# A change to a kernel

A Trainium2 kernel in Tile for eight cores. Each change is traced through the code before it is run; then its result is given, and at the end why.

## The reference

~~~python
import numpy as np
import jax
import jax.numpy as jnp
def _softmax(x, axis=-1):
    return jax.nn.softmax(x, axis=axis)
def _gelu(x):
    return jax.nn.gelu(x, approximate=True)
def _silu(x):
    return jax.nn.silu(x)
def _sigmoid(x):
    return jax.nn.sigmoid(x)
def _layernorm(x, axis=-1, eps=1e-05):
    m = jnp.mean(x, axis=axis, keepdims=True)
    v = jnp.var(x, axis=axis, keepdims=True)
    return (x - m) / jnp.sqrt(v + eps)
def _scatter_add(tgt, idx, src, axis=0):
    return tgt.at[idx].add(src)
def _segment_sum(src, seg, n):
    return jax.ops.segment_sum(src, seg, n)
kernel_name = 'mk_xattn_ffn_d1_seqx_r2_a7e938'
def setup_float32(seed: int=0):
    np.random.seed(seed)
    _w = jnp.asarray
    def _rec_inputs():
        import jax
        import jax.numpy as jnp
        _rk = jax.random.key(0)
        x = -0.0002928 + 1 * jax.random.normal(jax.random.fold_in(_rk, 1), (8, 1024, 512), jnp.float32)
        _lenS = 1024 - jax.random.randint(jax.random.fold_in(_rk, 7), (8,), 0, max(1, 1024 // 4) + 1, jnp.int32)
        _lenS2 = 64 - jax.random.randint(jax.random.fold_in(_rk, 8), (8,), 0, max(1, 64 // 4) + 1, jnp.int32)
        _ctx_1024P = jax.random.normal(jax.random.fold_in(_rk, 11), (8, 16, 512), jnp.float32)
        _ctx_1024c = jax.random.dirichlet(jax.random.fold_in(_rk, 511), 0.3 * jnp.ones((16,), jnp.float32), (8, 64))
        _ctx_1024t = jnp.einsum('bsk,bkd->bsd', _ctx_1024c, _ctx_1024P)
        _ctx_1024t = _ctx_1024t * jax.lax.rsqrt(jnp.mean(jnp.square(_ctx_1024t)) + 1e-12) * 0.953939
        ctx_1024 = 4.13588e-05 + 0.999923 * (_ctx_1024t + 0.3 * jax.random.normal(jax.random.fold_in(_rk, 611), (8, 64, 512), jnp.float32))
        return (x, ctx_1024)
    x, ctx_1024 = _rec_inputs()
    def _L0_xattn_setup():
        import jax, jax.numpy as jnp
        import numpy as np
        EMBED_DIM = 512
        NUM_HEADS = 16
        HEAD_DIM = EMBED_DIM // NUM_HEADS
        key = jax.random.key(0)
        ks = jax.random.split(key, 11)
        B, Q, K = (4, 512, 1024)
        s = 1.0 / np.sqrt(EMBED_DIM)
        return {'query': jax.random.normal(ks[0], (B, Q, EMBED_DIM), jnp.float32), 'key': jax.random.normal(ks[1], (B, K, EMBED_DIM), jnp.float32), 'value': jax.random.normal(ks[2], (B, K, EMBED_DIM), jnp.float32), 'Wq': jax.random.normal(ks[3], (EMBED_DIM, EMBED_DIM), jnp.float32) * s, 'bq': jnp.zeros((EMBED_DIM,), jnp.float32), 'Wk': jax.random.normal(ks[4], (EMBED_DIM, EMBED_DIM), jnp.float32) * s, 'bk': jnp.zeros((EMBED_DIM,), jnp.float32), 'Wv': jax.random.normal(ks[5], (EMBED_DIM, EMBED_DIM), jnp.float32) * s, 'bv': jnp.zeros((EMBED_DIM,), jnp.float32), 'Wo': jax.random.normal(ks[6], (EMBED_DIM, EMBED_DIM), jnp.float32) * s, 'bo': jnp.zeros((EMBED_DIM,), jnp.float32)}
    _L0_xattn_all = _L0_xattn_setup()
    _L0_xattn_in = {k: v for k, v in _L0_xattn_all.items() if k in ('Wq', 'bq', 'Wk', 'bk', 'Wv', 'bv', 'Wo', 'bo')}
    del _L0_xattn_all
    def _L0_ffn_setup():
        import jax, jax.numpy as jnp
        import numpy as np
        B, N, D = (4, 1024, 512)
        SPARSITY = 0.01
        key = jax.random.key(0)
        k1, k2, k3 = jax.random.split(key, 3)
        x = jax.random.normal(k1, (B, N, D), dtype=jnp.float32)
        spatial = jax.random.normal(k2, (D, D), dtype=jnp.float32) * 0.02
        freq = jnp.fft.fft(spatial, axis=-1)
        k = int(D * SPARSITY)
        mag = jnp.abs(freq)
        kth = jax.lax.top_k(mag, k)[0][:, -1:]
        w_sparse = jnp.where(mag >= kth, freq, 0.0 + 0j)
        bias = jax.random.normal(k3, (D,), dtype=jnp.float32) * 0.01
        return {'x': x, 'w_freq_real': jnp.real(w_sparse).astype(jnp.float32), 'w_freq_imag': jnp.imag(w_sparse).astype(jnp.float32), 'bias': bias}
    _L0_ffn_all = _L0_ffn_setup()
    _L0_ffn_in = {k: v for k, v in _L0_ffn_all.items() if k in ('w_freq_real', 'w_freq_imag', 'bias')}
    del _L0_ffn_all
    return {'x': x, 'ctx_1024': ctx_1024, 'L0_xattn_Wq': _L0_xattn_in['Wq'], 'L0_xattn_bq': _L0_xattn_in['bq'], 'L0_xattn_Wk': _L0_xattn_in['Wk'], 'L0_xattn_bk': _L0_xattn_in['bk'], 'L0_xattn_Wv': _L0_xattn_in['Wv'], 'L0_xattn_bv': _L0_xattn_in['bv'], 'L0_xattn_Wo': _L0_xattn_in['Wo'], 'L0_xattn_bo': _L0_xattn_in['bo'], 'L0_ffn_w_freq_real': _L0_ffn_in['w_freq_real'], 'L0_ffn_w_freq_imag': _L0_ffn_in['w_freq_imag'], 'L0_ffn_bias': _L0_ffn_in['bias']}
def reference_float32(x, ctx_1024, L0_xattn_Wq, L0_xattn_bq, L0_xattn_Wk, L0_xattn_bk, L0_xattn_Wv, L0_xattn_bv, L0_xattn_Wo, L0_xattn_bo, L0_ffn_w_freq_real, L0_ffn_w_freq_imag, L0_ffn_bias):
    import jax
    import jax.numpy as jnp
    def _L0_xattn_ref(query, key, value, Wq, bq, Wk, bk, Wv, bv, Wo, bo):
        import jax, jax.numpy as jnp
        import numpy as np
        EMBED_DIM = 512
        NUM_HEADS = 16
        HEAD_DIM = EMBED_DIM // NUM_HEADS
        B = query.shape[0]
        q = query @ Wq.T + bq
        k = key @ Wk.T + bk
        v = value @ Wv.T + bv
        q = q.reshape(B, -1, NUM_HEADS, HEAD_DIM)
        k = k.reshape(B, -1, NUM_HEADS, HEAD_DIM)
        v = v.reshape(B, -1, NUM_HEADS, HEAD_DIM)
        scores = jnp.einsum('bqhd,bkhd->bhqk', q, k) / np.sqrt(HEAD_DIM).astype(np.float32)
        probs = jax.nn.softmax(scores, axis=-1)
        out = jnp.einsum('bhqk,bkhd->bqhd', probs, v)
        out = out.reshape(B, -1, EMBED_DIM)
        return out @ Wo.T + bo
    def _L0_ffn_ref(x, w_freq_real, w_freq_imag, bias):
        import jax, jax.numpy as jnp
        import numpy as np
        B, N, D = (4, 1024, 512)
        SPARSITY = 0.01
        w = jax.lax.complex(w_freq_real, w_freq_imag)
        x_freq = jnp.fft.fft(x, axis=-1)
        y_freq = jnp.einsum('bnd,do->bno', x_freq, w)
        y = jnp.real(jnp.fft.ifft(y_freq, axis=-1))
        return y + bias
    x = x + _L0_xattn_ref(_layernorm(x, axis=-1), ctx_1024, ctx_1024, L0_xattn_Wq, L0_xattn_bq, L0_xattn_Wk, L0_xattn_bk, L0_xattn_Wv, L0_xattn_bv, L0_xattn_Wo, L0_xattn_bo)
    x = x + _L0_ffn_ref(_layernorm(x, axis=-1), L0_ffn_w_freq_real, L0_ffn_w_freq_imag, L0_ffn_bias)
    return x
_drawn_inputs = setup_float32
def setup_float32(seed=0):
    import zlib
    import numpy as np
    out = dict(_drawn_inputs(seed))
    spreads = {'L0_xattn_bq': (0.0, 0.394),
     'L0_xattn_bk': (0.0, 0.8),
     'L0_xattn_bv': (0.0, 0.1),
     'L0_xattn_bo': (0.0, 0.1)}
    factors = {'L0_ffn_bias': 8.0}
    for name, (base, spread) in spreads.items():
        noise = np.random.default_rng([zlib.crc32(name.encode()), seed]).standard_normal(out[name].shape)
        drawn = base * np.exp(spread * noise) if base else spread * noise
        out[name] = jnp.asarray(drawn.astype(out[name].dtype))
    for name, factor in factors.items():
        out[name] = (out[name] * factor).astype(out[name].dtype)
    return out
def setup_inputs():
    return {k: jnp.asarray(v).astype(jnp.bfloat16) for k, v in setup_float32(0).items()}
def reference(**inputs):
    out = reference_float32(**{k: v.astype(jnp.float32) for k, v in inputs.items()})
    return jax.tree.map(lambda v: v.astype(jnp.bfloat16), out)
~~~

## The kernel

This version passes the check below.

~~~python
import ml_dtypes
import numpy as np
from concourse import bass, mybir
from concourse.libnrt import ArmIdentity, get_fabric
BF = mybir.dt.bfloat16
F32 = mybir.dt.float32
ET = mybir.EngineType
AF = mybir.ActivationFunctionType
OP = mybir.AluOpType
D = 512
ISQ = 1.0 / float(np.sqrt(32.0))
WS = ("Wq", "Wk", "Wv", "Wo")
PE_COL = 1.0 / 1950
R_LO, R_HI = 1e-30, 1e20
XN_ENG = {"DVE": 0.33}
def input_shard_spec():
    return {"L0_xattn_" + k: (("core_a", "core_b"), "hbm") for k in WS}
def rank0_of(arm):
    base = arm.logical - arm.logical % 8
    for k in range(128):
        a = ArmIdentity(k, n=128)
        if a.logical == base:
            return a.pa
def dft_tables():
    n = np.arange(D)
    ang = 2.0 * np.pi * (np.outer(n, n) % D) / D
    c, s = np.cos(ang), np.sin(ang)
    c1, s1 = c.copy(), s.copy()
    c1[0], s1[0] = 0.0, 0.0
    f1 = np.zeros((8, 128, 4, 192))
    for r in range(8):
        rows = np.array([t * 128 + 16 * r + i for t in range(4) for i in range(16)])
        blk = np.concatenate([c1[:, rows], s1[:, rows], -c1[:, rows]], axis=1)
        f1[r] = blk.reshape(4, 128, 192).transpose(1, 0, 2)
    f2 = np.concatenate([c[:, 0:257], s[:, 1:256]], axis=1).reshape(4, 128, D).transpose(1, 0, 2) / D
    return f1.astype(ml_dtypes.bfloat16), f2.astype(ml_dtypes.bfloat16)
class Op:
    def __init__(self, name, engs, fn, deps=(), prio=0.0, ready=0.0, alloc=None, uses=()):
        self.name, self.engs, self.fn, self.prio, self.ready = name, engs, fn, prio, ready
        self.deps, self.alloc, self.uses = list(deps), alloc, list(uses)
CHUNKS = [(0, 1), (1, 1), (2, 2), (4, 1), (5, 1), (6, 1), (7, 1)]
ORDER = """
    warm0 wWk st0 wWq wWke:A wWqe:A wWv wWo warm1 wWve:D rs0 st1 wWoe:A xn0 bq bqe bW tWq tWk tWv ctx xT0 rs1 xn1
    st2 ctxe0 xT0e:A xT1 xT1e:D loads st3 ctxe1 q01 qe01:D rs2 q00 q11 q10 qe00:A k ke1 xn3 xT3 xT3e:A xn2 qe11:D
    qe10:D xT2 ke0 xb1 v s10 s00 ve1 xb2 s02 xT2e:A q20 ex00 s12 ve0 ex02 av0 nm0 q21 ex10 qe20:A s21 s20 qe21:D tWo
    ex12 ex21 ex20 xb4 av1 A0 A1 s23 aT0 aT0e:A nm1 aT1 aT1e:A A2 st4 A3 s22 tW Ae:A st5 wo1 st6 xb5 rs3 xn4 rs4
    ex23 M xT4 ex22 re1 rb1 x1T1 xn5 xb0 Me st7 xT5 xT4e:A xT5e:A wo0 rs5 x1T1e:A re0 av2 nm2 q31 qe31:D xn6 q30
    qe30:A xc0 q41 qe41:A q40 qe40:D av3 s32 ex32 xc1 aT2 rs6 aT2e:D s30 nm3 Mall ex30 f10 fi10 x1T0 s42 av4 nm4 s40
    wo2 xT6 rb0 x1T0e:D re2 ex42 aT4 aT4e:D ex40 xn7 f00 xT6e:A fi00 rb2 q50 xc2 av5 x1T2 q51 nm5 wo4 re4 xc4 qe50:A
    s50 aT5 x1T2e:A qe51:A ex50 s52 ex52 f20 fi20 xT7 aT5e:A av6 x1T4 wo5 xT7e:A x1T4e:A xb6 nm6 f40 re5 aT6 xc5 rb4
    fi40 aT6e:D rb5 q60 qe60:D aT3 q61 x1T5 x1T5e:A wo6 f50 qe61:A re6 aT3e:A x1T6 s62 xc6 ex62 xb7 fi50 s60 wo3
    ex60 rb6 x1T6e:D xb3 re3 av7 nm7 f60 fi60 x1T3 f6256 fi6256 x1T3e:A aT7 aT7e:D xc3 f30 rb3 fi30 wo7 re7 xc7 rb7
    x1T7+11 x1T7e:D f70+7 guard fi70 f7256 fi7256
"""
def kernel(tc, ins, outs):
    nc = tc.nc
    out = outs[0]
    x = ins["x"]
    ctx = ins["ctx_1024"]
    fab = get_fabric()
    f1_np, f2_np = dft_tables()
    ident_d = nc.inline_tensor(np.eye(128).astype(ml_dtypes.bfloat16), name="ident_c")
    f1_d = nc.inline_tensor(f1_np.reshape(8, 128, 768), name="f1_c")
    f2_d = nc.inline_tensor(f2_np.reshape(128, 2048), name="f2_c")
    pid = nc.partition_id([ET.SP])
    with (
        tc.sbuf_pool(name="const", bufs=1) as cp,
        tc.sbuf_pool(name="work", bufs=4) as wp,
        tc.sbuf_pool(name="slow", bufs=1) as zp,
        tc.psum_pool(name="psm", bufs=6) as psm,
        tc.psum_pool(name="psa", bufs=1) as psa,
    ):
        ident = cp.tile([128, 128], BF, name="ident")
        wn = {k: cp.tile([128, 256], BF, name=f"n{k}") for k in WS}
        ws = {k: cp.tile([128, 2, 128], BF, name=f"s{k}") for k in WS}
        ctxn = cp.tile([64, D], BF, name="ctxn")
        xp = [cp.tile([128, 1, D], BF, name=f"x{j}") for j in range(2)]
        xp += [cp.tile([128, 2, D], BF, name=f"xp{c}") for c in range(1, 4)]
        xt = [xp[0][:, 0, :], xp[1][:, 0, :]] + [xp[2 + c][:, u, :] for c in range(3) for u in range(2)]
        wr = cp.tile([128, 4, D], BF, name="wr")
        wi = cp.tile([128, 4, D], BF, name="wi")
        f1 = cp.tile([128, 4, 192], BF, name="f1")
        f2 = cp.tile([128, 4, D], BF, name="f2")
        brow = {k: cp.tile([1, D], BF, name="b" + k) for k in ("bq",)}
        bbc = {k: cp.tile([128, D], BF, name="b" + k) for k in ("bv", "bo", "fb")}
        def wload(eng, k):
            eng.dma_start(out=wn[k][:], in_=ins["L0_xattn_" + k][:, :])
        def xload(eng, i):
            n = 1 if i < 2 else 2
            j = i if i < 2 else 2 * (i - 1)
            eng.dma_start(out=xp[i][:], in_=x[bass.ds(pid, 1), j * 128:(j + n) * 128, :].rearrange("a (c p) i -> p (a c) i", p=128))
        def row(nm):
            return ins[nm][:].rearrange("(a n) -> a n", a=1)
        nc.scalar.dma_start(out=ident[:], in_=ident_d[:, :])
        wload(nc.scalar, "Wq")
        wload(nc.scalar, "Wk")
        wload(nc.gpsimd, "Wv")
        wload(nc.gpsimd, "Wo")
        for k in ("bq",):
            nc.gpsimd.dma_start(out=brow[k][:], in_=row("L0_xattn_" + k))
        xload(nc.sync, 0)
        xload(nc.sync, 1)
        nc.sync.dma_start(out=ctxn[:], in_=ctx[bass.ds(pid, 1), :, :].rearrange("a k d -> k (a d)"))
        xload(nc.sync, 2)
        def late_loads(e):
            def load(out, in_):
                d = nc.sync.dma_start(out=out, in_=in_)
                for k in WS:
                    tc.add_manual_dep(d.ins, evac[k].ins.name,
                                      mybir.DependencyInfo(mybir.DependencyClass.Sync, mybir.DependencyReason.DATA),
                                      reason="the weights go first")
            def fl(t, name):
                load(t[:], ins[name][:, :].rearrange("(c p) i -> p c i", p=128))
            def xl(i):
                j = 2 * (i - 1)
                load(xp[i][:], x[bass.ds(pid, 1), j * 128:(j + 2) * 128, :].rearrange("a (c p) i -> p (a c) i", p=128))
            load(bbc["bv"][:], row("L0_xattn_bv").to_broadcast([128, D]))
            load(f1[:].rearrange("p a b -> p (a b)"), f1_d[bass.ds(pid, 1), :, :].rearrange("a p f -> p (a f)"))
            fl(wr, "L0_ffn_w_freq_real")
            fl(wi, "L0_ffn_w_freq_imag")
            load(bbc["bo"][:], row("L0_xattn_bo").to_broadcast([128, D]))
            load(f2[:].rearrange("p a b -> p (a b)"), f2_d[:, :])
            xl(3)
            load(bbc["fb"][:], row("L0_ffn_bias").to_broadcast([128, D]))
            xl(4)
        nc.scalar.preload_act_table_set("natural_log_exp_and_others")
        eps = cp.tile([128, 1], F32, name="eps")
        nc.gpsimd.memset(eps[:], 1e-5)
        ones = cp.tile([1, 128], BF, name="ones")
        nc.gpsimd.memset(ones[:], 1.0)
        junk = cp.tile([128, D], BF, name="junk")
        warm = cp.tile([128, D], BF, name="warm")
        nc.vector.memset(warm[:], 0.0)
        kbd = cp.tile([128, 4, 2, 128], BF, name="kbd")
        nc.vector.memset(kbd[:], 0.0)
        vbd = cp.tile([128, 8, 66], BF, name="vbd")
        nc.vector.memset(vbd[:], 0.0)
        nc.vector.memset(vbd[0:64, :, 32:33], 1.0)
        nc.vector.memset(vbd[64:128, :, 65:66], 1.0)
        Mall = cp.tile([128, 4, D], BF, name="Mall")
        mine = cp.tile([64, D], BF, name="mine")
        stage = [cp.tile([128, D], BF, name=f"st{j}") for j in range(8)]
        land = cp.tile([128, 7, 8, D], BF, name="land")
        xb = [cp.tile([128, D], BF, name=f"xb{j}") for j in range(8)]
        wT = {k: cp.tile([128, 4, 2, 2, 128], BF, name="t" + k) for k in WS}
        ctxT = cp.tile([128, 4, 2, 64], BF, name="ctxT")
        bqc = cp.tile([128, 4], F32, name="bqc")
        AT = cp.tile([128, 4, 128], BF, name="AT")
        ps, sb, evac, pad = {}, {}, {}, {}
        ops = []
        def new(pool, key, shape, dt):
            if pool == "psa":
                ps[key] = psa.tile(shape, dt, name="psa_t")
                return ps[key]
            n = int(np.prod(shape[1:]))
            ap = psm.tile([128, D], F32, name="psm_t")[:]
            for _ in range(pad.get(key, 0)):
                nc.tensor.matmul(ap[:, 0:128], lhsT=warm[:, 0:128], rhs=warm[:, 0:128], start=True, stop=True)
            if dt == BF:
                ap = ap.bitcast(BF)
            ap = ap[0:shape[0], 0:n]
            if len(shape) == 3:
                ap = ap.rearrange("p (a b) -> p a b", a=shape[1])
            ps[key] = ap
            return ap
        def add(name, engs, cost, fn, deps=(), prio=0.0, ready=0.0, alloc=None, uses=()):
            if isinstance(engs, str):
                engs = {engs: cost}
            if alloc:
                alloc = (alloc, name)
                uses = [name] + list(uses)
            ops.append(Op(name, engs, fn, deps, prio, ready, alloc, uses))
        def move(e, o, i):
            return nc.vector.tensor_copy(o, i) if e == "DVE" else nc.scalar.copy(o, i)
        EVB = {"DVE": 0.34, "ACT": 0.48}
        def transpose_op(name, rows, dst, deps, prio, ready=0.0, cols=128):
            def pe(e):
                t = new("psm", name, [128, 4, cols], BF)
                for i, r in enumerate(rows()):
                    nc.tensor.transpose(t[:, i, :], r, ident[0:cols, 0:cols])
            add(name, "PE", cols * 4 * PE_COL, pe, list(deps) + (["warm1"] if name == "xT0" else []), prio, ready, alloc="psm")
            add(name + "e", EVB, 0, lambda e: move(e, dst(), ps[name][:]), [name], prio, uses=[name])
        def warm_pe(e, n=6):
            t = new("psm", "warm0", [128, D], F32) if n == 6 else ps["warm0"]
            for _ in range(n):
                nc.tensor.matmul(t, lhsT=warm[:, 0:128], rhs=warm[:], start=True, stop=True)
        add("warm0", "PE", 2.7, warm_pe, [], -20, 0.4, alloc="psm")
        add("warm1", "PE", 1.0, lambda e: warm_pe(e, 4), ["wWo", "warm0"], -20, uses=["warm0"])
        for w, k in enumerate(WS):
            def w_pe(e, k=k):
                t = new("psm", "w" + k, [128, 2, 128], BF)
                for i in range(2):
                    nc.tensor.transpose(t[:, i, :], wn[k][:, i * 128:(i + 1) * 128], ident[:])
            add("w" + k, "PE", 0.22, w_pe, ["warm0"], ready=(3.1, 3.3, 3.8, 4.4)[w], alloc="psm")
            add("w" + k + "e", {"DVE": .22, "ACT": .33}, 0,
                lambda e, k=k: evac.__setitem__(k, move(e, ws[k][:], ps["w" + k])), ["w" + k], uses=["w" + k])
        def w_bcast(e):
            with tc.collective(replica_groups=[list(range(8))], shared_outs=[wT[k][:] for k in WS], sems=4) as cc:
                incs = [cc.remote_dma_broadcast_einops(wT[k][:].rearrange("p a b t o -> p (a b) (t o)"),
                                                       ws[k][:].rearrange("p t o -> p (t o)"), remote_sem=cc.sems[n],
                                                       repeat="R p f -> S p R f") for n, k in enumerate(WS)]
                for n, k in enumerate(WS):
                    cc.wait_inc(cc.sems[n], incs[n], acquire=[wT[k][:]])
        add("bW", "POOL", 0.2, w_bcast, ["w" + k + "e" for k in WS])
        for n, k in enumerate(WS):
            add("t" + k, "DMA", 1.45 if n else 1.2, lambda e: None, ["t" + WS[n - 1] if n else "bW"])
        add("loads", "SP", 0.0, late_loads, ["w" + k + "e" for k in WS])
        add("tW", "POOL", 0.1, lambda e: None, ["tWo"])
        def ctx_pe(e):
            t = new("psm", "ctx", [128, 4, 64], BF)
            for i in range(4):
                nc.tensor.transpose(t[:, i, :], ctxn[:, i * 128:(i + 1) * 128], ident[0:64, 0:64])
        add("ctx", "PE", 0.22, ctx_pe, [], -8.4, 4.8, alloc="psm")
        add("ctxe0", {"ACT": .28}, 0, lambda e: move(e, ctxT[:, :, 0, :], ps["ctx"][:]), ["ctx"], -9, uses=["ctx"])
        add("ctxe1", {"ACT": .28}, 0, lambda e: move(e, ctxT[:, :, 1, :], ps["ctx"][:]), ["ctx"], -9, uses=["ctx"])
        def bq_pe(e):
            t = new("psm", "bq", [128, 4], F32)
            for i in range(4):
                nc.tensor.matmul(t[:, i:i + 1], lhsT=brow["bq"][:, i * 128:(i + 1) * 128], rhs=ones[:, 0:1],
                                 start=True, stop=True)
        add("bq", "PE", 0.18, bq_pe, [], -8.4, 4.8, alloc="psm")
        add("bqe", "DVE", 0.1, lambda e: nc.vector.tensor_copy(bqc[:], ps["bq"][:]), ["bq"], -9, uses=["bq"])
        def k_pe(e):
            t = new("psm", "k", [128, 4, 64], F32)
            for o in range(4):
                for i in range(4):
                    nc.tensor.matmul(t[:, o, :], lhsT=wT["Wk"][:, o, i // 2, i % 2, :], rhs=ctxT[:, i, 0, :],
                                     start=(i == 0), stop=(i == 3))
        def k_evac(hs):
            def fn(e):
                for h in hs:
                    dst = kbd[32 * h:32 * h + 32, :, h // 2, (h % 2) * 64:(h % 2) * 64 + 64]
                    src = ps["k"][32 * h:32 * h + 32, :, :]
                    if e == "ACT":
                        nc.scalar.mul(dst, src, ISQ)
                    else:
                        nc.vector.tensor_scalar(dst, src, ISQ, None, OP.mult)
            return fn
        add("k", "PE", 0.6, k_pe, ["ctxe0"] + ["tWk"], -7, alloc="psm")
        add("ke0", "DVE", 0.7, k_evac((0, 2)), ["k"], -7, uses=["k"])
        add("ke1", "ACT", 0.75, k_evac((1, 3)), ["k"], -7, uses=["k"])
        def v_pe(e):
            t = new("psm", "v", [128, D], F32)
            for i in range(4):
                nc.tensor.matmul(t[:], lhsT=ctxT[:, i, :, :].rearrange("p a k -> p (a k)"), rhs=wT["Wv"][:, :, i // 2, i % 2, :],
                                 start=(i == 0), stop=(i == 3))
        def v_evac(h):
            def half(t, p):
                return t[p].rearrange("p (u a d) -> p u a d", u=8, a=2)[:, :, h, :]
            p = slice(64 * h, 64 * h + 64)
            nc.vector.tensor_tensor(vbd[p, :, 33 * h:33 * h + 32], half(ps["v"], p), half(bbc["bv"], p), OP.add)
        add("v", "PE", 2048 * PE_COL, v_pe, ["ctxe0", "ctxe1"] + ["tWv"], 5, alloc="psm")
        for h in range(2):
            add(f"ve{h}", "DVE", 0.35, lambda e, h=h: v_evac(h), ["v"], 5, 11.5, uses=["v"])
        def spec1(k):
            def fn(e):
                if k == 0:
                    new("psm", "A0", [128, 4, 128], F32)
                for d in range(4):
                    nc.tensor.matmul(ps["A0"][:, k, :], lhsT=wr[:, d, k * 128:(k + 1) * 128], rhs=f1[:, d, 0:128],
                                     start=(d == 0), stop=False)
                for d in range(4):
                    nc.tensor.matmul(ps["A0"][:, k, :], lhsT=wi[:, d, k * 128:(k + 1) * 128], rhs=f1[:, d, 64:192],
                                     start=False, stop=(d == 3))
            return fn
        for k in range(4):
            add(f"A{k}", "PE", 1024 * PE_COL, spec1(k), [f"A{k - 1}"] if k else [], 6 + .1 * k, 15.1,
                alloc=None if k else "psm", uses=[] if not k else ["A0"])
        add("Ae", {"DVE": .6, "ACT": .48}, 0, lambda e: move(e, AT[:], ps["A0"][:]), ["A3"], 6, uses=["A0"])
        def spec2(e):
            t = new("psm", "M", [64, D], F32)
            for a, (lo, hi) in enumerate(((0, 257), (257, 512))):
                for k in range(4):
                    nc.tensor.matmul(t[:, lo:hi], lhsT=AT[:, k, a * 64:(a + 1) * 64], rhs=f2[:, k, lo:hi],
                                     start=(k == 0), stop=(k == 3))
        qs = cp.tile([64, 256], F32, name="qs")
        def spec_e(e):
            p = ps["M"]
            nc.vector.tensor_copy(qs[:, 0:255], p[:, 257:512])
            nc.vector.tensor_copy(mine[:, 0:257:256], p[:, 0:257:256])
            nc.vector.tensor_tensor(mine[:, 1:256], p[:, 1:256], qs[:, 0:255], OP.add)
            nc.vector.tensor_tensor(mine[:, 511:256:-1], p[:, 1:256], qs[:, 0:255], OP.subtract)
        def bcast(e):
            with tc.collective(replica_groups=[list(range(8))], shared_outs=[Mall[:]], sems=1) as cc:
                inc = cc.remote_dma_broadcast_einops(Mall[:], mine[:], remote_sem=cc.sems[0],
                                                     repeat="R (t i) c -> S (R i) t c",
                                                     sizes={"t": 4, "i": 16})
                cc.wait_inc(cc.sems[0], inc, acquire=[Mall[:]])
        add("M", "PE", 2048 * PE_COL, spec2, ["Ae"], 6, 16.9, alloc="psm")
        add("Me", "DVE", 1.12, spec_e, ["M"], 6, uses=["M"])
        add("Mall", "POOL", 3.2, bcast, ["Me"], 6)
        XREADY = (3.5, 4.3, 5.5, 5.5, 17.6, 17.6, 19.0, 19.0)
        T = 4.7
        CH = list(CHUNKS)
        chunk_of = {j0 + u: (c, u) for c, (j0, n) in enumerate(CH) for u in range(n)}
        def st1(e, c, u, j):
            st = wp.tile([128, 6], F32, name="st")
            nc.vector.bn_stats(st[:], xt[j])
            nc.vector.bn_aggr(sb["mv", c][:, u, :], st[:])
        def rs1(e, c, lo, hi):
            rs = sb["rs", c][:, lo:hi, :]
            nc.scalar.activation(rs, sb["mv", c][:, lo:hi, 1:2], AF.Ln, bias=eps[:])
            nc.scalar.activation(rs, rs, AF.Exp, scale=-0.5)
        def xn(e, c, u, j):
            sb["xn", j] = wp.tile([128, D], BF, name="xn")
            eng = nc.vector if e == "DVE" else nc.gpsimd
            eng.tensor_scalar(sb["xn", j][:], xt[j], sb["mv", c][:, u, 0:1], sb["rs", c][:, u, :],
                              OP.subtract, OP.mult)
        def xb_f(e, j):
            nc.gpsimd.tensor_tensor(xb[j][:], xt[j], bbc["bo"][:], OP.add)
        def q_pe(e, c, n, h):
            t = new("psm", f"q{c}{h}", [128, 2, n], F32)
            for a in range(2):
                o = 2 * h + a
                for i in range(4):
                    nc.tensor.matmul(t[:, a, :], lhsT=wT["Wq"][:, o, i // 2, i % 2, :],
                                     rhs=sb["xT", c][:, i, :], start=(i == 0), stop=(i == 3))
        def q_ev(e, c, n, h):
            t, d = ps[f"q{c}{h}"], sb["qT", c][:, 2 * h:2 * h + 2, :]
            if e == "DVE":
                nc.vector.tensor_tensor(d, t, bqc[:, 2 * h:2 * h + 2].unsqueeze(2).to_broadcast([128, 2, n]), OP.add)
            else:
                for a in range(2):
                    nc.scalar.activation(d[:, a, :], t[:, a, :], AF.Identity, bias=bqc[:, 2 * h + a:2 * h + a + 1])
        def s_pe(e, c, n, o, w):
            t = new("psm", f"s{c}{o}", [128, 2 * w, n], F32)
            for a in range(2 * w):
                nc.tensor.matmul(t[:, a, :], lhsT=kbd[:, o + a // 2, a % 2, :], rhs=sb["qT", c][:, o + a // 2, :],
                                 start=True, stop=True)
        def s_ex(e, c, o, w):
            nc.scalar.activation(sb["ex", c][:, 2 * o:2 * o + 2 * w, :], ps[f"s{c}{o}"], AF.Exp)
        for c, (j0, nt) in enumerate(CH):
            b, n = j0 * T, nt * 128
            bl, bq_ = (-7, -7.6) if c == 0 else (b, b)
            sb["mv", c] = cp.tile([128, nt, 2], F32, name=f"mv{c}")
            sb["rs", c] = cp.tile([128, nt, 1], F32, name=f"rs{c}")
            sb["xT", c] = cp.tile([128, 4, n], BF, name=f"xT{c}")
            sb["qT", c] = cp.tile([128, 4, n], BF, name=f"qT{c}")
            sb["ex", c] = cp.tile([128, 8, n], BF, name=f"ex{c}")
            for u in range(nt):
                j = j0 + u
                add(f"st{j}", "DVE", 0.8, lambda e, c=c, u=u, j=j: st1(e, c, u, j), ["xn1"] if j > 1 else [], bl - 3, XREADY[j])
                add(f"xn{j}", XN_ENG, 0, lambda e, c=c, u=u, j=j: xn(e, c, u, j), [f"rs{c}"], bl - 2.5)
                add(f"xb{j}", "POOL", 1.35, lambda e, j=j: xb_f(e, j), [], b + 8, max(XREADY[j], 15.6))
                transpose_op(f"xT{j}",
                             lambda j=j: [sb["xn", j][:, i * 128:(i + 1) * 128] for i in range(4)],
                             lambda c=c, u=u: sb["xT", c][:, :, u * 128:u * 128 + 128], [f"xn{j}"], bl - 1.5)
            add(f"rs{c}", "ACT", 0.43, lambda e, c=c, nt=nt: rs1(e, c, 0, nt), [f"st{j0 + u}" for u in range(nt)])
            for h in range(2):
                add(f"q{c}{h}", "PE", 8 * n * PE_COL, lambda e, c=c, n=n, h=h: q_pe(e, c, n, h),
                    [f"xT{j0 + u}e" for u in range(nt)] + ["tWq"], bq_ + h, alloc="psm")
                add(f"qe{c}{h}", {"DVE": .06 + .27 * nt, "ACT": .4 + .16 * nt}, 0,
                    lambda e, c=c, n=n, h=h: q_ev(e, c, n, h), [f"q{c}{h}", "bqe"], bq_ + h, uses=[f"q{c}{h}"])
            w = 2 // nt
            for o in range(0, 4, w):
                add(f"s{c}{o}", "PE", 2 * w * n * PE_COL, lambda e, c=c, n=n, o=o, w=w: s_pe(e, c, n, o, w),
                    [f"qe{c}{o // 2}", "ke0", "ke1"], b + 1 + o * .5, alloc="psm")
                add(f"ex{c}{o}", "ACT", 0.48, lambda e, c=c, o=o, w=w: s_ex(e, c, o, w),
                    [f"s{c}{o}"], b + 1 + o * .5, uses=[f"s{c}{o}"])
        def av(e, j):
            t = new("psa", f"av{j}", [128, 2, 512], F32)
            c, o = chunk_of[j][0], chunk_of[j][1] * 128
            for u in range(8):
                nc.tensor.matmul(t[:, u // 4, (u % 4) * 66:(u % 4) * 66 + 66], lhsT=sb["ex", c][:, u, o:o + 128],
                                 rhs=vbd[:, u, :], start=True, stop=True)
        rcs = cp.tile([128, 8, 2, 8], F32, name="rcs")
        okl = cp.tile([128, 128], F32, name="okl")
        okh = cp.tile([128, 128], F32, name="okh")
        nok = cp.tile([128, 1], F32, name="nok")
        bad = cp.tile([128, 1], F32, name="bad")
        landb = cp.tile([128, 7], F32, name="landb")
        badb = cp.tile([128, 8], BF, name="badb")
        nc.gpsimd.memset(landb[:], 0.0)
        def norm(e, j):
            pv = ps[f"av{j}"][:, :, 0:264].rearrange("p a (h e) -> p a h e", e=33)
            rc = rcs[:, j, :, :].unsqueeze(3)
            nc.vector.reciprocal(rc, pv[:, :, :, 32:33])
            at = sb["at", j] = wp.tile([128, D], BF, name="at")
            nc.vector.tensor_tensor(at[:].rearrange("p (a h e) -> p a h e", a=2, h=8), pv[:, :, :, 0:32],
                                    rc.to_broadcast([128, 2, 8, 32]), OP.mult)
        def wo(e, j):
            t = new("psm", f"wo{j}", [128, D], F32)
            for i in range(4):
                nc.tensor.matmul(t[:], lhsT=sb["aT", j][:, i, :], rhs=wT["Wo"][:, :, i // 2, i % 2, :], start=(i == 0), stop=(i == 3))
        def resid(e, j):
            sb["x1", j] = wp.tile([128, D], BF, name="x1")
            sm = sb["sm", j] = wp.tile([128, 1], F32, name="sm")
            nc.vector.scalar_tensor_tensor(sb["x1", j][:], ps[f"wo{j}"][:], 1.0, xb[j][:], OP.mult, OP.add, accum_out=sm[:])
        def x1b(e, j):
            sb["x1b", j] = wp.tile([128, D], BF, name="x1b")
            nc.vector.tensor_tensor(sb["x1b", j][:], sb["x1", j][:], bbc["fb"][:], OP.add)
        def rs2(e, j):
            rs = sb["rs2", j] = wp.tile([128, 1], F32, name="rs2")
            em = wp.tile([128, 1], F32, name="em")
            sq = wp.tile([128, 1], F32, name="sq")
            nc.scalar.activation(em[:], sb["sm", j][:], AF.Square, scale=1.0 / D)
            nc.scalar.activation(em[:], em[:], AF.Identity, scale=-1.0, bias=eps[:])
            nc.scalar.activation(junk[:], sb["x1", j][:], AF.Square, accum_out=sq[:])
            nc.scalar.activation(rs[:], sq[:], AF.Ln, scale=1.0 / D, bias=em[:])
            nc.scalar.activation(rs[:], rs[:], AF.Exp, scale=-0.5)
        def tr_dst(nm, j):
            sb[nm, j] = wp.tile([128, 4, 128], BF, name=nm)
            return sb[nm, j][:]
        def parts(j):
            return [(0, 512)] if j < 6 else [(0, 256), (256, 512)]
        def ffn(e, j, lo, hi):
            t = new("psm", f"f{j}{lo}", [128, D], F32)
            for i in range(4):
                nc.tensor.matmul(t[:, lo:hi], lhsT=sb["x1T", j][:, i, :], rhs=Mall[:, i, lo:hi], start=(i == 0), stop=(i == 3))
        def final(e, j, lo, hi):
            nc.vector.scalar_tensor_tensor(stage[j][:, lo:hi], ps[f"f{j}{lo}"][:, lo:hi], sb["rs2", j][:],
                                           sb["x1b", j][:, lo:hi], OP.mult, OP.add)
        for j in range(8):
            b, c = j * T + 4, chunk_of[j][0]
            add(f"av{j}", "PE", 528 * PE_COL, lambda e, j=j: av(e, j), ["ve0", "ve1"] + [f"ex{c}{o}" for o in range(0, 4, 2 // CH[c][1])],
                b, alloc="psa")
            add(f"nm{j}", "DVE", 0.89, lambda e, j=j: norm(e, j), [f"av{j}"], b, uses=[f"av{j}"])
            transpose_op(f"aT{j}", lambda j=j: [sb["at", j][:, i * 128:(i + 1) * 128] for i in range(4)],
                         lambda j=j: tr_dst("aT", j), [f"nm{j}"], b + 1)
            add(f"wo{j}", "PE", 2048 * PE_COL, lambda e, j=j: wo(e, j), [f"aT{j}e"] + ["tWo"],
                b + 2, alloc="psm")
            add(f"re{j}", "DVE", 0.62, lambda e, j=j: resid(e, j), [f"wo{j}", f"xb{j}"], b + 2, uses=[f"wo{j}"])
            add(f"rb{j}", "ACT", 1.25, lambda e, j=j: rs2(e, j), [f"re{j}"], b + 3)
            add(f"xc{j}", "DVE", 0.34, lambda e, j=j: x1b(e, j), [f"re{j}"], b + 3.5)
            transpose_op(f"x1T{j}", lambda j=j: [sb["x1", j][:, i * 128:(i + 1) * 128] for i in range(4)],
                         lambda j=j: tr_dst("x1T", j), [f"re{j}"], b + 3)
            for lo, hi in parts(j):
                add(f"f{j}{lo}", "PE", 4 * (hi - lo) * PE_COL, lambda e, j=j, lo=lo, hi=hi: ffn(e, j, lo, hi),
                    [f"x1T{j}e", "Mall"], b + 4, alloc="psm")
                add(f"fi{j}{lo}", "DVE", 0.1 + 0.56 * (hi - lo) / 512, lambda e, j=j, lo=lo, hi=hi: final(e, j, lo, hi),
                    [f"f{j}{lo}", f"rb{j}", f"xc{j}"], b + 4, uses=[f"f{j}{lo}"])
        def guard(e):
            rv = rcs[:].rearrange("p j a h -> p (j a h)")
            nc.vector.tensor_scalar(okl[:], rv, R_LO, None, OP.is_ge)
            nc.vector.scalar_tensor_tensor(okh[:], rv, R_HI, okl[:], OP.is_le, OP.mult)
            nc.vector.tensor_reduce(nok[:], okh[:], mybir.AxisListType.X, OP.add)
            nc.vector.tensor_scalar(bad[:], nok[:], -1.0, 128.0, OP.mult, OP.add)
            nc.vector.tensor_copy(badb[:, 7:8], bad[:])
        add("guard", "DVE", 1.2, guard, [f"nm{j}" for j in range(8)], 7 * T + 7.2)
        steps = {o.name: o for o in ops}
        done = set()
        with tc.manual_schedule(engines={ET.PE, ET.DVE, ET.Activation, ET.Pool}):
            for tok in ORDER.split():
                n, _, k = tok.partition("+")
                n, _, e = n.partition(":")
                pad[n] = int(k or 0)
                o = steps[n]
                assert done.issuperset(o.deps), n
                o.fn({"D": "DVE", "A": "ACT", "": next(iter(o.engs))}[e])
                done.add(n)
        assert len(done) == len(ops)
        last = [n.partition("+")[0] for n in ORDER.split() if n[:2] == "fi" or n == "guard"]
        pieces = [(int(n[2]), int(n[3:]), hi) for n in last if n != "guard" for lo, hi in parts(int(n[2])) if lo == int(n[3:])]
        flag_at = min(last.index("guard") + 1, len(pieces))
        with tc.collective(replica_groups=[list(range(8))], shared_outs=[land[:], landb[:]], sems=len(pieces) + 1) as cc:
            sems = cc.sems
            for arm in tc.SwitchCoreId(engines=[ET.Pool], n=128):
                r = arm.logical % 8
                d = rank0_of(arm)
                if r != 0:
                    m = fab.get_dma_mask(arm.pa.rid, int(arm.pa.se_id), d.rid, int(d.se_id))
                    for n, (j, lo, hi) in enumerate(pieces + [(None, 0, 0)]):
                        if n == flag_at:
                            cc.remote_dma(landb[:, r - 1:r], bad[:], remote_sem=sems[-1],
                                          pid=d.pnc, routing_id=d.rid, dma_engine_mask=m)
                        if j is None:
                            break
                        cc.remote_dma(land[:, r - 1, j, lo:hi], stage[j][:, lo:hi], remote_sem=sems[n],
                                      pid=d.pnc, routing_id=d.rid, dma_engine_mask=m)
                else:
                    cc.wait_entry_barrier(synchronizes=[land[:], landb[:]])
                    for n, (j, lo, hi) in enumerate(pieces + [(None, 0, 0)]):
                        if n == flag_at:
                            cc.wait_inc(sems[-1], 80, acquire=[landb[:]])
                        if j is None:
                            break
                        cc.wait_inc(sems[n], 80, acquire=[land[:, :, j, lo:hi]])
        for arm in tc.SwitchCoreId(engines=[ET.SP], n=128):
            if arm.logical % 8 == 0:
                for j, lo, hi in pieces:
                    nc.sync.dma_start(out=out[0, j * 128:(j + 1) * 128, lo:hi], in_=stage[j][:, lo:hi])
                    nc.sync.dma_start(out=out[1:8, j * 128:(j + 1) * 128, lo:hi].rearrange("b p d -> p b d"),
                                      in_=land[:, :, j, lo:hi])
        onec = cp.tile([128, 1], BF, name="onec")
        nc.gpsimd.memset(onec[:], 1.0)
        nc.vector.tensor_copy(badb[:, 0:7], landb[:])
        pf = psm.tile([128, D], F32, name="psm_t")
        nc.tensor.matmul(pf[0:1, 0:8], lhsT=onec[:], rhs=badb[:], start=True, stop=True)
        cnt = cp.tile([1, 1], F32, name="cnt")
        flag = cp.tile([1, 1], mybir.dt.int32, name="flag")
        nc.vector.tensor_reduce(cnt[:], pf[0:1, 0:8], mybir.AxisListType.X, OP.add)
        nc.vector.tensor_scalar(flag[:], cnt[:], 0.0, None, OP.is_gt)
        unsafe = nc.values_load(flag[0:1, 0:1], engines=[ET.SP, ET.PE, ET.DVE, ET.Activation, ET.Pool], min_val=0, max_val=1)
        with tc.If(unsafe > 0):
            with tc.For_i(0, 8, 1) as bi:
                nc.sync.dma_start(out=ctxn[:], in_=ctx[bass.ds(bi, 1), :, :].rearrange("a k d -> k (a d)"))
                ctx_pe("")
                for a in range(2):
                    nc.vector.tensor_copy(ctxT[:, :, a, :], ps["ctx"])
                k_pe("")
                k_evac((0, 1, 2, 3))("DVE")
                v_pe("")
                v_evac(0)
                v_evac(1)
                with tc.For_i(0, 1024, 128) as ti:
                    xz = xp[0][:, 0, :]
                    nc.sync.dma_start(out=xz, in_=x[bass.ds(bi, 1), bass.ds(ti, 128), :].rearrange("a p i -> p (a i)"))
                    xt[0] = xz
                    CH[0] = (0, 1)
                    for k in ("xT", "qT", "ex"):
                        sb[k, 0] = sb[k, 6]
                    st1("DVE", 0, 0, 0)
                    st1("DVE", 0, 0, 0)
                    rs1("ACT", 0, 0, 1)
                    xn("DVE", 0, 0, 0)
                    xb_f("POOL", 0)
                    def flip(dst, src):
                        t = new("psm", "flip", [128, 4, 128], BF)
                        for i in range(4):
                            nc.tensor.transpose(t[:, i, :], src[:, i * 128:(i + 1) * 128], ident[:])
                        nc.vector.tensor_copy(dst, t)
                    flip(sb["xT", 0][:], sb["xn", 0][:])
                    for h in range(2):
                        q_pe("", 0, 128, h)
                        q_ev("ACT", 0, 128, h)
                    sc = psa.tile([128, 2, 512], F32, name="psa_t")
                    for o in range(4):
                        nc.tensor.matmul(sc[:, o // 2, (o % 2) * 256:(o % 2) * 256 + 256], lhsT=sb["qT", 0][:, o, :],
                                         rhs=kbd[:, o, :, :].rearrange("p a k -> p (a k)"), start=True, stop=True)
                    mx = zp.tile([128, 16], F32, name="mx")
                    sh = wr[:].rearrange("p a b -> p (a b)").bitcast(F32).rearrange("p (h k) -> p h k", k=64)
                    pz = wi[:].rearrange("p a b -> p (a b)")[:, 0:1024]
                    sv = sc[:].rearrange("p a (h k) -> p (a h) k", k=64)
                    nc.vector.tensor_reduce(mx[:], sv, mybir.AxisListType.X, OP.max)
                    nc.vector.tensor_tensor(sh, sv, mx[:].unsqueeze(2).to_broadcast([128, 16, 64]), OP.subtract)
                    nc.scalar.activation(pz, sh.rearrange("p h k -> p (h k)"), AF.Exp)
                    for g in range(2):
                        flip(sb["ex", 0][:, 4 * g:4 * g + 4, :], pz[:, g * 512:(g + 1) * 512])
                    av("", 0)
                    norm("", 0)
                    sb["aT", 0] = wp.tile([128, 4, 128], BF, name="aT")
                    flip(sb["aT", 0][:], sb["at", 0][:])
                    wo("", 0)
                    resid("", 0)
                    rs2("", 0)
                    x1b("", 0)
                    sb["x1T", 0] = wp.tile([128, 4, 128], BF, name="x1T")
                    flip(sb["x1T", 0][:], sb["x1", 0][:])
                    ffn("", 0, 0, 512)
                    oz = stage[0] = xp[1][:, 0, :]
                    final("", 0, 0, 512)
                    nc.sync.dma_start(out=out[bass.ds(bi, 1), bass.ds(ti, 128), :].rearrange("a p i -> p (a i)"), in_=oz)
~~~

## The check

Each version is built for the chip and then run in the instruction-level simulator with its race detector on. The run must end, and the outputs must be finite and agree with the reference within bounds. A version can fail by a data race, a semaphore race, a deadlock, NaN or inf, wrong values, a read of memory that it has not written, or a refusal by the build. The simulator fills memory that was never written with NaN and refuses most reads of bytes that still belong to an earlier tile. Tile gives a tile its slot at its first write; tiles of one tag take their slots in the order in which the code first writes them, while other ready work may be reordered; a deadlock over slots is found when the kernel is built.

## Change 1, to the kernel above

~~~diff
--- before.py
+++ after.py
@@ -25,13 +25,11 @@
     n = np.arange(D)
     ang = 2.0 * np.pi * (np.outer(n, n) % D) / D
     c, s = np.cos(ang), np.sin(ang)
-    c1, s1 = c.copy(), s.copy()
-    c1[0], s1[0] = 0.0, 0.0
-    f1 = np.zeros((8, 128, 4, 192))
+    f1 = np.zeros((8, 128, 2, 256))
     for r in range(8):
         rows = np.array([t * 128 + 16 * r + i for t in range(4) for i in range(16)])
-        blk = np.concatenate([c1[:, rows], s1[:, rows], -c1[:, rows]], axis=1)
-        f1[r] = blk.reshape(4, 128, 192).transpose(1, 0, 2)
+        blk = [m[0:256, rows[par::2]] for par in range(2) for m in (c, s, s, -c)]
+        f1[r] = np.concatenate(blk, axis=1).reshape(2, 128, 256).transpose(1, 0, 2)
     f2 = np.concatenate([c[:, 0:257], s[:, 1:256]], axis=1).reshape(4, 128, D).transpose(1, 0, 2) / D
     return f1.astype(ml_dtypes.bfloat16), f2.astype(ml_dtypes.bfloat16)
 class Op:
@@ -40,17 +38,17 @@
         self.deps, self.alloc, self.uses = list(deps), alloc, list(uses)
 CHUNKS = [(0, 1), (1, 1), (2, 2), (4, 1), (5, 1), (6, 1), (7, 1)]
 ORDER = """
-    warm0 wWk st0 wWq wWke:A wWqe:A wWv wWo warm1 wWve:D rs0 st1 wWoe:A xn0 bq bqe bW tWq tWk tWv ctx xT0 rs1 xn1
-    st2 ctxe0 xT0e:A xT1 xT1e:D loads st3 ctxe1 q01 qe01:D rs2 q00 q11 q10 qe00:A k ke1 xn3 xT3 xT3e:A xn2 qe11:D
-    qe10:D xT2 ke0 xb1 v s10 s00 ve1 xb2 s02 xT2e:A q20 ex00 s12 ve0 ex02 av0 nm0 q21 ex10 qe20:A s21 s20 qe21:D tWo
-    ex12 ex21 ex20 xb4 av1 A0 A1 s23 aT0 aT0e:A nm1 aT1 aT1e:A A2 st4 A3 s22 tW Ae:A st5 wo1 st6 xb5 rs3 xn4 rs4
-    ex23 M xT4 ex22 re1 rb1 x1T1 xn5 xb0 Me st7 xT5 xT4e:A xT5e:A wo0 rs5 x1T1e:A re0 av2 nm2 q31 qe31:D xn6 q30
-    qe30:A xc0 q41 qe41:A q40 qe40:D av3 s32 ex32 xc1 aT2 rs6 aT2e:D s30 nm3 Mall ex30 f10 fi10 x1T0 s42 av4 nm4 s40
-    wo2 xT6 rb0 x1T0e:D re2 ex42 aT4 aT4e:D ex40 xn7 f00 xT6e:A fi00 rb2 q50 xc2 av5 x1T2 q51 nm5 wo4 re4 xc4 qe50:A
-    s50 aT5 x1T2e:A qe51:A ex50 s52 ex52 f20 fi20 xT7 aT5e:A av6 x1T4 wo5 xT7e:A x1T4e:A xb6 nm6 f40 re5 aT6 xc5 rb4
-    fi40 aT6e:D rb5 q60 qe60:D aT3 q61 x1T5 x1T5e:A wo6 f50 qe61:A re6 aT3e:A x1T6 s62 xc6 ex62 xb7 fi50 s60 wo3
-    ex60 rb6 x1T6e:D xb3 re3 av7 nm7 f60 fi60 x1T3 f6256 fi6256 x1T3e:A aT7 aT7e:D xc3 f30 rb3 fi30 wo7 re7 xc7 rb7
-    x1T7+11 x1T7e:D f70+7 guard fi70 f7256 fi7256
+    warm0 wWq wWk st0 wWqe:A wWv st1 wWve:A wWo rs0 warm1 wWoe:A wWke:D rs1 xn0 bW loads bq st3 xT0 tWq ctx xT0e:A
+    xn1 ctxe1 bqe st2 xT1 ctxe0 tWk q00 xT1e:D q01 rs2 q10 qe00:A tWv xn3 q11 qe01:D qe10:A xn2 xT3 qe11:D k xT3e:D
+    tWo xT2 ke1 ke0 v xT2e:A s00 tW ve1 s12 ex00 s02 ve0 q21 ex12 ex02 s10 A5:D qe21:A av0 q20 nm0 ex10 s22 A6:D
+    A4:G qe20:A av1 aT0 A7:D s23 ex22 s20 xb1 nm1 s21 ex23 A0 aT0e:A A1 A2 ex20 aT1 xb0 st4 A3 ex21 wo0 aT1e:A Ae:D
+    rs3 xb5 st6 av3 wo1 xn4 rs5 nm3 xb6 xT4 M xT4e:A re1 xb7 re0 q30 rb1 aT3 Me x1T0 q31 xb3 qe30:A av2 xc0 x1T1
+    aT3e:A xn6 s30 x1T0e:D x1T1e:A xT6 Mall xc1 wo3 ex30 xT6e:D nm2 qe31:A q51 rb0 re3 s32 q50 qe51:D x1T3 ex32 st7
+    aT2 x1T3e:A s52 xb2 f10 aT2e:D rb3 qe50:D st5 wo2 xb4 ex52 fi10 rs4 s50 xc3 rs6 f30 re2 ex50 xn7 rb2 x1T2 xn5
+    xT7 fi30 f00 xc2 x1T2e:A av6 xT7e:A fi00 f20 nm6 q61 fi20 q60 qe61:A aT6 qe60:D av4 aT6e:A xT5 nm4 s60 xT5e:A
+    s62 wo6 ex60 ex62 q41 re6 aT4 q40 xc6 aT4e:A qe41:D av7 rb6 qe40:D x1T6 nm7 wo4 x1T6e:A s42 re4 s40 ex42 f60 xc4
+    ex40 x1T4 fi60 f6256 rb4 x1T4e:D av5 fi6256 aT7 f40 nm5 aT7e:D aT5 fi40 wo7 aT5e:A guard wo5 re7 re5 x1T7 rb7
+    x1T7e:D x1T5 xc7 f7256 xc5 x1T5e:A f70 fi7256 rb5 f50 fi70 fi50
 """
 def kernel(tc, ins, outs):
     nc = tc.nc
@@ -60,7 +58,7 @@
     fab = get_fabric()
     f1_np, f2_np = dft_tables()
     ident_d = nc.inline_tensor(np.eye(128).astype(ml_dtypes.bfloat16), name="ident_c")
-    f1_d = nc.inline_tensor(f1_np.reshape(8, 128, 768), name="f1_c")
+    f1_d = nc.inline_tensor(f1_np.reshape(8, 128, 512), name="f1_c")
     f2_d = nc.inline_tensor(f2_np.reshape(128, 2048), name="f2_c")
     pid = nc.partition_id([ET.SP])
     with (
@@ -79,7 +77,8 @@
         xt = [xp[0][:, 0, :], xp[1][:, 0, :]] + [xp[2 + c][:, u, :] for c in range(3) for u in range(2)]
         wr = cp.tile([128, 4, D], BF, name="wr")
         wi = cp.tile([128, 4, D], BF, name="wi")
-        f1 = cp.tile([128, 4, 192], BF, name="f1")
+        f1 = cp.tile([128, 2, 256], BF, name="f1")
+        wf = cp.tile([128, 4, 2, D], BF, name="wf")
         f2 = cp.tile([128, 4, D], BF, name="f2")
         brow = {k: cp.tile([1, D], BF, name="b" + k) for k in ("bq",)}
         bbc = {k: cp.tile([128, D], BF, name="b" + k) for k in ("bv", "bo", "fb")}
@@ -109,15 +108,15 @@
                     tc.add_manual_dep(d.ins, evac[k].ins.name,
                                       mybir.DependencyInfo(mybir.DependencyClass.Sync, mybir.DependencyReason.DATA),
                                       reason="the weights go first")
-            def fl(t, name):
-                load(t[:], ins[name][:, :].rearrange("(c p) i -> p c i", p=128))
             def xl(i):
                 j = 2 * (i - 1)
                 load(xp[i][:], x[bass.ds(pid, 1), j * 128:(j + 2) * 128, :].rearrange("a (c p) i -> p (a c) i", p=128))
             load(bbc["bv"][:], row("L0_xattn_bv").to_broadcast([128, D]))
             load(f1[:].rearrange("p a b -> p (a b)"), f1_d[bass.ds(pid, 1), :, :].rearrange("a p f -> p (a f)"))
-            fl(wr, "L0_ffn_w_freq_real")
-            fl(wi, "L0_ffn_w_freq_imag")
+            for t, k in ((wr, "real"), (wi, "imag")):
+                w = ins["L0_ffn_w_freq_" + k]
+                load(t[1:128, 0, :], w[1:128, :])
+                load(t[:, 1:4, :], w[128:512, :].rearrange("(c p) i -> p c i", p=128))
             load(bbc["bo"][:], row("L0_xattn_bo").to_broadcast([128, D]))
             load(f2[:].rearrange("p a b -> p (a b)"), f2_d[:, :])
             xl(3)
@@ -128,6 +127,8 @@
         nc.gpsimd.memset(eps[:], 1e-5)
         ones = cp.tile([1, 128], BF, name="ones")
         nc.gpsimd.memset(ones[:], 1.0)
+        for t in (wr, wi):
+            nc.gpsimd.memset(t[0:1, 0, :], 0.0)
         junk = cp.tile([128, D], BF, name="junk")
         warm = cp.tile([128, D], BF, name="warm")
         nc.vector.memset(warm[:], 0.0)
@@ -251,20 +252,29 @@
             nc.vector.tensor_tensor(vbd[p, :, 33 * h:33 * h + 32], half(ps["v"], p), half(bbc["bv"], p), OP.add)
         add("v", "PE", 2048 * PE_COL, v_pe, ["ctxe0", "ctxe1"] + ["tWv"], 5, alloc="psm")
         for h in range(2):
-            add(f"ve{h}", "DVE", 0.35, lambda e, h=h: v_evac(h), ["v"], 5, 11.5, uses=["v"])
+            add(f"ve{h}", "DVE", 0.35, lambda e, h=h: v_evac(h), ["v", "loads"], 5, 11.5, uses=["v"])
+        def fold(n):
+            def fn(e):
+                t = (wr, wi)[n // 2]
+                eng = nc.vector if e == "DVE" else nc.gpsimd
+                eng.tensor_tensor(wf[:, n, :, :], t[:, 0:2, :], t[:, 2:4, :], (OP.add, OP.subtract)[n % 2])
+            return fn
         def spec1(k):
             def fn(e):
                 if k == 0:
                     new("psm", "A0", [128, 4, 128], F32)
-                for d in range(4):
-                    nc.tensor.matmul(ps["A0"][:, k, :], lhsT=wr[:, d, k * 128:(k + 1) * 128], rhs=f1[:, d, 0:128],
-                                     start=(d == 0), stop=False)
-                for d in range(4):
-                    nc.tensor.matmul(ps["A0"][:, k, :], lhsT=wi[:, d, k * 128:(k + 1) * 128], rhs=f1[:, d, 64:192],
-                                     start=False, stop=(d == 3))
+                for par in range(2):
+                    dst = ps["A0"][:, k, :].rearrange("p (a m q) -> p a m q", a=2, q=2)[:, :, :, par]
+                    for n in range(2):
+                        for d in range(2):
+                            nc.tensor.matmul(dst, lhsT=wf[:, 2 * n + par, d, k * 128:(k + 1) * 128],
+                                             rhs=f1[:, d, (2 * par + n) * 64:(2 * par + n + 1) * 64],
+                                             start=(n + d == 0), stop=(n + d == 2))
             return fn
+        for n in range(4):
+            add(f"A{n + 4}", {"DVE": 0.62, "POOL": 2.6}, 0, fold(n), ["loads"], 6, (13.6, 13.6, 15.1, 15.1)[n])
         for k in range(4):
-            add(f"A{k}", "PE", 1024 * PE_COL, spec1(k), [f"A{k - 1}"] if k else [], 6 + .1 * k, 15.1,
+            add(f"A{k}", "PE", 512 * PE_COL, spec1(k), [f"A{k - 1}"] if k else [f"A{n}" for n in range(4, 8)], 6 + .1 * k, 15.1,
                 alloc=None if k else "psm", uses=[] if not k else ["A0"])
         add("Ae", {"DVE": .6, "ACT": .48}, 0, lambda e: move(e, AT[:], ps["A0"][:]), ["A3"], 6, uses=["A0"])
         def spec2(e):
@@ -286,7 +296,7 @@
                                                      repeat="R (t i) c -> S (R i) t c",
                                                      sizes={"t": 4, "i": 16})
                 cc.wait_inc(cc.sems[0], inc, acquire=[Mall[:]])
-        add("M", "PE", 2048 * PE_COL, spec2, ["Ae"], 6, 16.9, alloc="psm")
+        add("M", "PE", 2048 * PE_COL, spec2, ["Ae", "loads"], 6, 16.9, alloc="psm")
         add("Me", "DVE", 1.12, spec_e, ["M"], 6, uses=["M"])
         add("Mall", "POOL", 3.2, bcast, ["Me"], 6)
         XREADY = (3.5, 4.3, 5.5, 5.5, 17.6, 17.6, 19.0, 19.0)
@@ -339,9 +349,9 @@
             sb["ex", c] = cp.tile([128, 8, n], BF, name=f"ex{c}")
             for u in range(nt):
                 j = j0 + u
-                add(f"st{j}", "DVE", 0.8, lambda e, c=c, u=u, j=j: st1(e, c, u, j), ["xn1"] if j > 1 else [], bl - 3, XREADY[j])
+                add(f"st{j}", "DVE", 0.8, lambda e, c=c, u=u, j=j: st1(e, c, u, j), ["loads"] if j > 3 else [], bl - 3, XREADY[j])
                 add(f"xn{j}", XN_ENG, 0, lambda e, c=c, u=u, j=j: xn(e, c, u, j), [f"rs{c}"], bl - 2.5)
-                add(f"xb{j}", "POOL", 1.35, lambda e, j=j: xb_f(e, j), [], b + 8, max(XREADY[j], 15.6))
+                add(f"xb{j}", "POOL", 1.35, lambda e, j=j: xb_f(e, j), ["loads"], b + 8, max(XREADY[j], 15.6))
                 transpose_op(f"xT{j}",
                              lambda j=j: [sb["xn", j][:, i * 128:(i + 1) * 128] for i in range(4)],
                              lambda c=c, u=u: sb["xT", c][:, :, u * 128:u * 128 + 128], [f"xn{j}"], bl - 1.5)
@@ -421,7 +431,7 @@
                 b + 2, alloc="psm")
             add(f"re{j}", "DVE", 0.62, lambda e, j=j: resid(e, j), [f"wo{j}", f"xb{j}"], b + 2, uses=[f"wo{j}"])
             add(f"rb{j}", "ACT", 1.25, lambda e, j=j: rs2(e, j), [f"re{j}"], b + 3)
-            add(f"xc{j}", "DVE", 0.34, lambda e, j=j: x1b(e, j), [f"re{j}"], b + 3.5)
+            add(f"xc{j}", "DVE", 0.34, lambda e, j=j: x1b(e, j), [f"re{j}", "loads"], b + 3.5)
             transpose_op(f"x1T{j}", lambda j=j: [sb["x1", j][:, i * 128:(i + 1) * 128] for i in range(4)],
                          lambda j=j: tr_dst("x1T", j), [f"re{j}"], b + 3)
             for lo, hi in parts(j):
@@ -446,7 +456,7 @@
                 pad[n] = int(k or 0)
                 o = steps[n]
                 assert done.issuperset(o.deps), n
-                o.fn({"D": "DVE", "A": "ACT", "": next(iter(o.engs))}[e])
+                o.fn({"D": "DVE", "A": "ACT", "G": "POOL", "": next(iter(o.engs))}[e])
                 done.add(n)
         assert len(done) == len(ops)
         last = [n.partition("+")[0] for n in ORDER.split() if n[:2] == "fi" or n == "guard"]
~~~

### Trace

1. The diff, hunk by hunk.
- `dft_tables`: `f1` becomes [8,128,2,256], with 256 frequency rows and eight blocks of 32 columns (c, s, s, -c per parity). Row 0 is no longer zeroed.
- `ORDER`: rewritten, with new tokens `A4:G`, `A5:D`, `A6:D`, `A7:D`. It fixes slot order in `psm` (6), `psa` (1) and the `wp` tags (4 each).
- `f1_d` has 512 columns; `f1` tile is [128,2,256]; new tile `wf` is [128,4,2,512] bf16.
- `late_loads`: `wr` and `wi` are loaded as `t[1:128, 0, :]` and `t[:, 1:4, :]`.
- New `nc.gpsimd.memset(t[0:1, 0, :], 0.0)`.
- `fold`, the new `spec1` with a step-2 PSUM output, ops `A4`..`A7`.
- `"loads"` added to several deps; `st2` and `st3` lose `xn1`; `"G"` maps to POOL.

2. Who writes `wr` and `wi`? The memset covers partition 0, chunk 0. The first DMA covers partitions 1..127 of chunk 0 from rows 1..127, and the second covers chunks 1..3. The three regions are disjoint and fill the tile. Zeroed weight row 0 replaces `c1[0], s1[0] = 0`. `loads` stands at position 17 of `ORDER`, ahead of `A4`..`A7`, so the reads are traced after the writes and Tile adds the waits. All four `w..e` tokens precede `loads`, so `evac[k]` exists. The Trainium skill, page "DMA: Bandwidth & Descriptors", states that a 127-partition transfer runs on one engine; 127 descriptors are far below its limit.

3. Is the fold right? For row n, cos(2π(d+256)n/512) = (-1)^n cos(2πdn/512). Even n needs W[d]+W[d+256]; odd n needs the difference. `wf[:,0]` = wr sum, `wf[:,1]` = wr difference, `wf[:,2]` = wi sum, `wf[:,3]` = wi difference, from chunks 0:2 and 2:4. `lhsT=wf[:, 2*n+par]` gives 0 and 2 for par 0, 1 and 3 for par 1. `rows[i]` has the parity of i, since `t*128 + 16*r` is even. Row 0 folds as 0 ± W[256], the old result. `fold` operands are all SBUF bf16 from partition 0, legal on DVE and GpSimd.

4. `rhs` columns: par 0, n 0 reads 0:64 = [c,s] even; n 1 reads 64:128 = [s,-c] even; par 1 reads 128:192 and 192:256. The sums are wr·c + wi·s and wr·s − wi·c, as in the old 0:128 and 64:192 windows. `dst` addresses column a·64 + 2m + par, shape [128,2,32], 64 values; value (a,m) belongs to `rows[2m+par]`, which restores the old layout for `AT`.

5. Do the interleaved groups in one bank destroy each other? `A0` is 4×128 fp32 = one bank. For k=0, par 0: (n,d) = (0,0) start, (0,1), (1,0), (1,1) stop, as `n + d == 2` only there. Par 1 then starts. The Trainium skill, page "PSUM — Partial Sum Buffer", states that a first matmul clears written-bits, not data, over the bank, that a strided output sets bits only on its own columns, and that matmuls complete in program order. Par 0 has finished before par 1 clears its bits, and nothing accumulates there later. The same holds through k=3, par 1. Matmuls of other tiles between `A2` and `A3` (`aT1`) go to another live tile, so another bank. All 512 columns are written before `Ae`. Its pairing rule for stepped outputs concerns narrow transposes; this output is an fp32 matmul. Whether the builder accepts a step-2 output is not printed.

6. Python dependency assert: spot traces hold. `st2`, `st3` precede `rs2`; `A4`..`A7` precede `A0`; `Ae` precedes `M`; `ex20`..`ex23` precede `av3`; `xb5` precedes `re5`; `nm7` and `nm5` precede `guard`; `f7256`, `rb7`, `xc7` precede `fi7256`. `xp[2]`, read by `st3`, is loaded before the schedule.

7. `psa` has one slot. Order: `av0 nm0`, `av1 nm1`, `av3 nm3`, `av2 nm2`, `av6 nm6`, `av4 nm4`, `av7 nm7`, `av5 nm5`. Each reader precedes the next writer.

8. `psm` has six slots; live count at each allocation. Start: warm0, wWq, wWk = 3; the evacuations and `warm1` empty it. bq, xT0, ctx = 3. Then q00, q01, q10, q11 overlap with xT1 and xT3, at most 3. k, xT2, v: `ke1 ke0` come before `v`, at most 2. s00, s12 with v = 3; s02, q21, s12 = 3. s22, aT0, s23 = 3; after `ex22`: aT0, s23, s20, s21 = 4; `ex23` frees one, `A0` makes 4. `aT0e` and `ex20` free two; aT1, then `ex21`, wo0: A0, aT1, wo0 = 3. wo0, wo1, xT4, M = 4. M, q30, aT3, then `Me`, x1T0, q31 = 4; `qe30`, x1T1 = 4 (aT3, x1T0, q31, x1T1); `aT3e`, s30 = 4; two evacuations, then q31, s30, xT6, wo3 = 4. Later: q50, aT2, s52, f10 = 4. The tail holds wo7, wo5, then x1T5, f7256, f70, f50, at most 3. Every reader token follows its allocation before six are live, so each wait points backwards in `ORDER`.

9. `wp` tags, four slots. `xn`: each is freed by its `xT` soon after; order 0,1,3,2,4,6,7,5, at most 2 live. `x1`: re1, re0, re3, re2; `x1` 1 is last read by `xc1`, 0 by `rb0`, 3 by `xc3`, 2 by `xc2`, all before `re6`. Then 6, 4, 7, 5: at most 2 live besides finished ones. `x1b`: xc0, xc1, then `fi10` frees 1, xc3, `fi30`, xc2, `fi00`, `fi20`; at most 2. Tail: xc6, xc4, `fi6256`, `fi40`, xc7, xc5. `rs2`: rb1, rb0, rb3 = 3, `fi10`, rb2 = 3. `x1T`: 0, 1, 3 = 3, `f10`, `f30`, then 2. `at`, `aT`, `sm` stay below 4. No tag waits on a later reader.

10. Does a queue block on a collective? On Pool, `bW` precedes `A4`; `A4` needs the `wr` load, which waits on the `evac` copies that precede `bW`. `Mall` needs `Me` ← `M` ← `Ae` ← `A0..A3` ← `A4`, all earlier. `f10` follows `Mall`. The DVE folds `A5`, `A6`, `A7` sit between `ve0`, `nm0`, `nm1` and have both inputs in quadrant 0. `pieces` is rebuilt from the new `fi` order: ten pieces, `guard` at index 7 of `last`, `flag_at` = 8, `sems` = 11, with 80 unchanged per semaphore.

11. Space: `wf` adds 8192 bytes per partition and `f1` drops 512. Large tiles: `land` 56 KiB, `wT` 16, `stage` 8, `xb` 8, `xp` 8, `ex` 16, `xT`+`qT` 16, `wr`/`wi`/`f2`/`Mall` 16, `wp` about 24, small tiles about 16: near 184 KiB, plus 7.5 gives about 192, roughly 16 KiB under the usable 208. Precision: the folded weights take one more bf16 rounding, on sparse weights where the two rows rarely meet; the effect is small. The slow path reuses `wr` and `wi` after the folds, as tracked writes.

12. Weighing. No fault was followed to a failure. The riskiest new access is the step-2 accumulation into the shared bank `A0`; `start=(n + d == 0), stop=(n + d == 2)` inside `for par in range(2)` closes each group before the next opens. Next come builder acceptance of that output and the rounding in `wf`. The forecast is a pass.

Verdict before the run: it passes the check (chance of passing: 80 in 100).

### Result

The version passed the check.

## Why change 1 passed

A near version gave wrong values:

~~~text
AssertionError: relative error 1.170385e+00 > 2e-2
assert 1.1703846697387505 < 0.02
~~~

From that version to this one:

~~~diff
--- before.py
+++ after.py
@@ -29,5 +29,5 @@
     for r in range(8):
         rows = np.array([t * 128 + 16 * r + i for t in range(4) for i in range(16)])
-        blk = [m[0:256, rows[par::2]] for par in range(2) for m in (c, -s, s, c)]
+        blk = [m[0:256, rows[par::2]] for par in range(2) for m in (c, s, s, -c)]
         f1[r] = np.concatenate(blk, axis=1).reshape(2, 128, 256).transpose(1, 0, 2)
     f2 = np.concatenate([c[:, 0:257], s[:, 1:256]], axis=1).reshape(4, 128, D).transpose(1, 0, 2) / D
~~~

The tightest point is the sign of the rebuilt table. `spec1` multiplies folded `wr` by the first two blocks of a parity and folded `wi` by the next two. With `(c, s, s, -c)`, half 0 of `A0` is wr·c + wi·s and half 1 is wr·s − wi·c, the negated imaginary part of the spectrum. The unchanged `spec_e` needs that sign. The real part of the inverse transform is re·c − im·s, and the code forms it as `p[:, 1:256]` plus `qs` (`OP.add`) and the mirrored columns `511:256:-1` with `OP.subtract`. This rule comes from the code.

The near version's `(c, -s, s, c)` keeps half 0 and negates half 1, so `qs` changes sign. Columns m and 512−m of `mine` trade places for m = 1..255, and only columns 0 and 256 stay right. The values stay finite and are wrong. The message, `relative error 1.170385e+00`, names no place, but this is the only line that differs.

The step-2 groups in bank `A0` hold because each closes before the next `start`. The Trainium skill, page "PSUM — Partial Sum Buffer", states that a first matmul clears written-bits, not data. On the chip: not run.

The trace in hindsight. Step 4 decided it: it recomputed "wr·c + wi·s and wr·s − wi·c" and matched the old windows, which is the line the near version broke. It did not follow the sign into `spec_e`.

Step 11 is false in "small tiles about 16". They add up to about 21.5 KiB, so the total is about 197 KiB, roughly 11 under 208, not 192 and 16 under. The kernel still fits.

Step 5 left the builder's acceptance of the step-2 output open, and step 11 estimated the rounding in `wf` without a figure. The result settles both, for the build and the simulator.

To carry over. When a change rebuilds a DFT table for a folded transform, write out each output half as a signed sum of `wr` and `wi` terms. Then match those signs against the unchanged stage that adds and subtracts the halves.
